# A change to a kernel

A Trainium2 kernel in raw Bass. Each change is traced through the code before it is run; then its result is given, and at the end why.

## The inputs

From the reference program:

~~~python
kernel_name = 'mk_seq_preln_d1_jaxref_r4_8b9ab8'
~~~

The reference program's inputs, by name, type and shape:

~~~text
L0_attn_x: float32 [2, 1024, 512]
L0_attn_Wq: float32 [512, 64]
L0_attn_Wk: float32 [512, 64]
L0_attn_Wv: float32 [512, 128]
L0_attn_Wo: float32 [128, 512]
L0_attn_Wb: float32 [512, 64]
L0_attn_bb: float32 [64]
L0_attn_Wd: float32 [512, 64]
L0_attn_bd: float32 [64]
L0_ffn_w1: float32 [1408, 512]
L0_ffn_w2: float32 [1408, 512]
L0_ffn_w3: float32 [512, 1408]
~~~

## The kernel

This version passes the check below. Parts that the changes do not touch are left out, as marked.

~~~python
import concourse.bass as bass
from concourse import mybir
from contextlib import ExitStack
class Steps:
    def __init__(self):
        self.n = 0
    def next(self):
        self.n += 1
        return self.n
def build_gated_delta_ternary_ffn(nc, x, Wq, Wk, Wv, Wo, Wb, bb, Wd, bd, w1, w2, w3, out):
    f32, f16, u32 = mybir.dt.float32, mybir.dt.float16, mybir.dt.uint32
    ALU, ACT, AX = mybir.AluOpType, mybir.ActivationFunctionType, mybir.AxisListType
    B, T, D = x.shape
    K, V, H = Wq.shape[1], Wv.shape[1], w1.shape[0]
    P = 128
    C = T // P
    DT, HT = D // P, H // P
    G = C // 2
    NL = 7
    FRONT = C
    QUICK = (0, 1, 3)
    GATED = 4
    LN_EPS, Q_EPS = 1e-5, 1e-8
    WN = HT * D
    QU = 4
    SL = WN // QU
    XS = 2048.0
    HS = 64.0
    ROUND = 1.5 * 2.0 ** 23
    QS = 3
# ... lines 31 to 36 left out
    with ctx:
        def sb(name, shape, dt=f32):
            return ctx.enter_context(nc.sbuf_tensor(name, shape, dt))
        def pb(name, dt=f32, n=512):
            return ctx.enter_context(nc.psum_tensor(name, [P, n], dt))
        def sem(name):
            return ctx.enter_context(nc.semaphore(name))
        x_sb = sb("x_sb", [P, B, C, D])
        XT = DT * 512
        w_nat = sb("w_nat", [P, 3 * WN + XT])
        nat = [w_nat[:, at:at + WN] for at in (0, WN + XT, 2 * WN + XT)]
        w12T, w3T = sb("w12T", [P, 2 * DT, H], f16), sb("w3T", [P, HT, D], f16)
        wqk = sb("wqk", [P, DT, 2 * K])
# ... lines 50 to 54 left out
        X = sb("X", [P, NL, 2 * P])
# ... lines 56 to 67 left out
        ident = sb("ident", [P, P])
        ident16 = ident[:, :].bitcast(f16)
        ones = sb("ones", [P, P])
        mask = sb("mask", [P, NL, P // 2])
        sc = sb("sc", [P, B, P])
        abs_part = sb("abs_part", [P, 3, QU])
# ... lines 74 to 80 left out
        GT = sb("GT", [P, P])
        own = sb("own", [P, 2, P])
        batch = sb("batch", [P, B])
        S = sb("S", [P, V])
# ... lines 85 to 93 left out
            def __init__(self, flat):
                self.sp = flat[:, 0:2 * P].rearrange("p (a n) -> p a n", a=2)
                self.e_b, self.e_d, self.z_abs, self.z_pos, self.z_ln, self.u_1 = (
                    flat[:, n * P:(n + 1) * P] for n in range(2, 8))
# ... lines 98 to 101 left out
        bank = [pb(f"ffn{n}") for n in range(3)]
        lev, oc, pd = pb("lev", n=1024), pb("oc", n=1024), pb("pd")
        pab = [lev[:, b * 512:(b + 1) * 512] for b in range(B)]
        pco = [oc[:, b * 512:(b + 1) * 512] for b in range(B)]
        own_at = oc[:, 2 * P:2 * P + B]
        gt_at, upd_at = oc[:, 512 + P:512 + 2 * P], lev[:, 0:P]
        xb_in = [[sem(f"x_in{c}_{b}") for b in range(B)] for c in range(C)]
        var_ready, guess_ready = sem("var_ready"), sem("guess_ready")
# ... lines 110 to 125 left out
        ABS = (slice(0, 2), slice(2, 3))
        ABS_ACT, ABS_ACT_DONE = (3, 4, 5, 6, 7, 8, 9), (5, 7)
# ... lines 128 to 143 left out
        def steady(c):
            return c - len([q for q in QUICK if q < c])
        def kept(c, a, b):
            return store[:, c, a * P:b * P]
        def FG(c, l):
            if l == 0:
                return kept(c, 1, 3)
            return X_odd[:, l - 1, :] if c == 1 else X[:, l - 1, :]
        def F(c, l):
            return FG(c, l)[:, 0:P]
        def Gk(c, l):
            return FG(c, l)[:, P:2 * P]
        def halves(c):
            return xs_odd if c % 2 else xs
        def query_beta(c):
            return store[:, c, :].rearrange("p (a n) -> p a n", n=P)[:, 0:4:3, :]
        def key_decay(c):
            return kept(c, 1, 3).rearrange("p (a n) -> p a n", a=2)
        def half(b):
            return slice(b * K, (b + 1) * K)
        def second(ap, l):
            return ap.rearrange("p (n two h) -> p n two h", two=2, h=2 ** l)[:, :, 1, :]
        def level(ap, l):
            return ap.rearrange("p (n h) -> p n h", h=2 ** l)
        off = [0]
        for l in range(NL):
            off.append(off[-1] + P // 2 ** (l + 1))
        def tot_of(c, l):
            return tot[:, c % 2, off[l - 1]:off[l]]
        def factors(c, l):
            n = P // 2 ** (l + 1)
            at = 2 * (2 * P - P // 2 ** l * 2)
            return tmk[:, c % 2, at:at + 4 * n]
        def scratch(c):
            return (scratch_front if c < GATED else scratch_late)[c % 2]
        def turned(c):
            return xnT[:, c % 2, :, :, :]
        def t_bank(c, b):
            return bank[b]
        def z_bank(c):
            return bank[2]
        def wo_bank(c, b):
            return bank[b] if c == 0 else pab[b]
        def sums_at(which):
            return (lev, pd)[which][:, ABS[which]]
        UNITS = HT + DT
        PE_AFTER = {"levels": (2, 7), "o": (4, 9), "wo": (5, 10)}
        DVE_AFTER = {"chain0": (0, 5), "chain1": (0, 5), "masks": (2, 7), "state": (4, 9),
                     "resid": (5, 11), "norm2": (5, 11), "apply": (6, 12), "xlo": (7, 12)}
        ACT_AFTER = {"gt": (2, 7), "oT": (4, 9), "xhi": (7, 12)}
        POOL_AFTER = {"fetch": (0, 3), "norm2": (6, 11), "xlo": (7, 12)}
# ... lines 195 to 200 left out
        EXPS_AT = {(0, 11): (4, 5), (0, 13): (6,), (1, 12): (7,)}
        GATES_AT = {(0, 11): (4,), (0, 12): (5,), (0, 14): (6,), (1, 13): (7,)}
        R3_CUT = (0, 5 * P, H)
        def stages(after, u):
            return [(s, k) for s in after for k in range(2) if after[s][k] == u]
        def tile(c, b):
            return x_sb[:, b, c, :]
        def xT_tile(c, b):
            at = 2 * (c % 2) + b
            return xT[:, c // 2, :, :, at * P:(at + 1) * P].rearrange("p s t n -> p (s t) n")
        def tiles(ap):
            return ap.rearrange("p (t n) -> p t n", t=DT)
        carried = Steps()
        def carry_wait():
            n = carried.next()
            nc.vector.memset(idle[:, n - 1:n], 0.0)
        block = ctx.enter_context(nc.Block())
        @block.sync
        def _(sp_):
            def load_x(c):
                for b in range(B):
                    sp_.dma_start(x_sb[:, b, c, :], x_v[:, b, c, :]
                                  ).then_inc(xb_in[c][b], 16)
            def load_w(n, h):
                if n < 2:
                    at = slice(0, 6) if h == 0 else slice(6, HT)
                    sp_.dma_start(nat[n].rearrange("p (j c) -> p j c", j=HT)[:, at, :], wn_v[n][:, at, :]
                                  ).then_inc(w_in[n][h], 16)
                else:
                    at = slice(2 * h, 2 * h + 2)
                    sp_.dma_start(nat[2].rearrange("p (t r) -> p t r", t=DT)[:, at, :], w3_v[:, at, :]
                                  ).then_inc(w_in[n][h], 16)
            load_x(0)
# ... lines 234 to 251 left out
            def turn_x(c):
                for b in range(B):
                    sp_.wait_ge((xlo0_ready, xlo1_ready)[b], c + 1)
                    sp_.dma_start_transpose(xT_tile(c, b), halves(c)[:, b, :, :].rearrange("p s n -> p (s n)")
                                            ).then_inc(xT_in, 16)
            def turn_w12(j):
                sp_.wait_ge(quantised12, j + 1)
                sp_.dma_start_transpose(w12T[:, :, j * P:(j + 1) * P],
                                        q12[:, j % QS, :, :].rearrange("p a n -> p (a n)")
                                        ).then_inc(w12_in[j % QS], 16)
            def turn_w3(j):
                sp_.wait_ge(quantised3, j + 1)
                if j == 0:
                    sp_.wait_ge(stored, GATED)
                sp_.dma_start_transpose(w3T[:, j, :].rearrange("p (t n) -> p t n", t=DT), q3[:, j % QS, :]
                                        ).then_inc(w3_in[j % QS], 16)
            def store_y(g, m):
                sp_.wait_ge(y_ready, 4 * g + m + 1)
                sp_.dma_start(out_v[:, m % 2, 2 * g + m // 2, :],
                              x_sb[:, m % 2, 2 * g + m // 2, :]).then_inc(y_stored, 16)
# ... lines 272 to 291 left out
        def _(pool):
            st = Steps()
            def link(ins):
                ins.then_inc(pool_steps, 1)
                pool.wait_ge(pool_steps, st.next())
# ... lines 297 to 302 left out
            def make_masks(levels):
                pool.wait_ge(filled, 1)
                for l in levels:
                    h, n = 2 ** l, P // 2 ** (l + 1)
                    m = level(mask[:, l, :], l)
                    link(nc.gpsimd.affine_select(out=m, in_=level(ones[:, 0:P // 2], l),
                                                     compare_op=ALU.is_ge, fill=0.0, base=0,
                                                     pattern=[[-2 * h, n], [0, h]], channel_multiplier=1))
                    made = nc.gpsimd.affine_select(out=m, in_=m, compare_op=ALU.is_gt, fill=0.0, base=h,
                                                   pattern=[[2 * h, n], [0, h]], channel_multiplier=-1)
                made.then_inc(masks_made, 1)
            def rstd(c, n, mv, rs, scale, after=None):
                var = mv[:, c, :, 1]
                link(nc.gpsimd.tensor_tensor(ve[:, n, :], var, rconst[:, 0, :], ALU.add))
                link(nc.gpsimd.tensor_tensor(rs0[:, n, :], ve[:, n, :], rconst[:, 1, :], ALU.pow))
                link(nc.gpsimd.tensor_tensor(rs1[:, n, 0, :], rs0[:, n, :], rs0[:, n, :], ALU.mult))
                link(nc.gpsimd.tensor_tensor(rs1[:, n, 1, :], rs1[:, n, 0, :], ve[:, n, :], ALU.mult))
                link(nc.gpsimd.tensor_scalar(rs1[:, n, 0, :], rs1[:, n, 1, :], -0.5 * scale, 1.5 * scale,
                                             ALU.mult, ALU.add))
                return nc.gpsimd.tensor_tensor(rs[:, c, :], rs1[:, n, 0, :], rs0[:, n, :], ALU.mult)
            def norm(c):
                pool.wait_ge(stats_ready, steady(c) + 1)
                link(rstd(c, c, mv, rs, 1.0))
                nc.gpsimd.tensor_scalar(shift[:, c:c + 1], mv[:, c, 0, 0:1], rs[:, c, 0:1], -1.0,
                                        ALU.mult, ALU.mult).then_inc(rstd_ready, 1)
# ... lines 328 to 341 left out
            def fetch(c):
                pool.wait_ge(beta_ready, c + 1)
                if c > 1:
                    pool.wait_ge(state_ready, c - 1)
                for l in range(NL):
                    t = (kept(c, 3, 4) if l == 0 else tot_of(c, l)).rearrange("p (n two) -> p n two", two=2)
                    m = factors(c, l).rearrange("p (a n two) -> p a n two", a=2, two=2)
                    prod = nc.gpsimd.tensor_tensor(tot_of(c, l + 1), t[:, :, 0], t[:, :, 1], ALU.mult)
                    if l < NL - 1:
                        prod.then_inc(pool_steps, 1)
                    nc.gpsimd.tensor_copy(m[:, 0, :, 1], t[:, :, 0])
                    turn = nc.gpsimd.tensor_copy(m[:, 1, :, 0], t[:, :, 1])
                    if l < NL - 1:
                        pool.wait_ge(pool_steps, st.next())
                turn.then_inc(factors_ready, 1)
                nc.gpsimd.tensor_tensor(own[:, c % 2, :], kept(c, 0, 1), Gk(c, 0), ALU.mult).then_inc(own_ready, 1)
            def round12(j):
                for n in range(2):
                    at = nat[n][:, j * D:(j + 1) * D]
                    done = nc.gpsimd.tensor_scalar(at, at, inv[:, n:n + 1], ROUND, ALU.mult, ALU.add)
                done.then_inc(pool_rounded12, 1)
            def round3(k):
                t, h = k % DT, k // DT
                at = nat[2][:, t * H + R3_CUT[h]:t * H + R3_CUT[h + 1]]
                nc.gpsimd.tensor_scalar(at, at, inv[:, 2:3], ROUND, ALU.mult, ALU.add).then_inc(pool_rounded3, 1)
            def norm2(c):
                pool.wait_ge(stats2_ready, c + 1)
                rstd(c, C + c, mv2, rs2, XS).then_inc(rstd2_ready, 1)
            def attn(s, c):
                if s == "fetch":
                    fetch(c)
                if s == "norm2":
                    norm2(c)
                if s == "xlo":
                    xlo(c)
            def xlo(c):
                if c > 1:
                    pool.wait_ge(xT_in, 16 * B * (c - 1))
                pool.wait_ge(xhi_ready, B * c + 1)
                nc.gpsimd.tensor_tensor(halves(c)[:, 0, 1, :], xn2[:, 0, :], halves(c)[:, 0, 0, :],
                                        ALU.subtract).then_inc(xlo0_ready, 1)
            make_masks(range(3, NL))
            make_masks(range(1, 3))
            norm(2)
# ... lines 386 to 425 left out
        def _(act):
            st = Steps()
            def link(ins):
                ins.then_inc(act_steps, 1)
                act.wait_ge(act_steps, st.next())
            for b in range(B):
                nc.scalar.dma_start(bias[half(b), 0:1], bb.rearrange("(k o) -> k o", o=1)).then_inc(bias_in, 16)
                nc.scalar.dma_start(bias[half(b), 1:2], bd.rearrange("(k o) -> k o", o=1)).then_inc(bias_in, 16)
            nc.scalar.preload_act_table_set("natural_log_exp_and_others")
            def evacuate_T(c):
                act.wait_ge(tile_T, 2 * c + 1)
                if c > 1:
                    act.wait_ge(v_done, c - 1)
                nc.scalar.activation(turned(c)[:, :, 0, :], tiles(t_bank(c, 0)[:, :]), ACT.Copy
                                     ).then_inc(xnT0_ready, 1)
                act.wait_ge(tile_T, 2 * c + 2)
                nc.scalar.activation(turned(c)[:, :, 1, :], tiles(t_bank(c, 1)[:, :]), ACT.Copy
                                     ).then_inc(xnT1_ready, 1)
            def guess(c):
                for b in range(B):
                    root = rs0[:, c, b:b + 1]
                    act.wait_ge(var_ready, B * QUICK.index(c) + b + 1)
                    link(nc.scalar.activation(root, mv[:, c, b, 1:2], ACT.Ln, bias=rconst[:, 0, 0:1]))
                    nc.scalar.activation(root, root, ACT.Exp, scale=-0.5).then_inc(guess_ready, 1)
            def vcopy(c):
                act.wait_ge(v_done, c + 1)
                nc.scalar.activation(kept(c, 4, 6), pd[:, 0:B * V], ACT.Copy).then_inc(v_stored, 1)
            def apply(c):
                act.wait_ge(rstd_ready, steady(c) + 1)
                if c > 1:
                    act.wait_ge(tile_T, 2 * c - 3)
                nc.scalar.activation(xn[:, c % 2, 0, :], tile(c, 0), ACT.Identity, scale=rs[:, c, 0:1],
                                     bias=shift[:, c:c + 1]).then_inc(xn0_ready, 1)
            def zcopy(c):
                act.wait_ge(proj_done, c + 1)
                z = z_bank(c)[:, :].rearrange("p (a b n) -> p a b n", a=2, b=B)
                for b in range(B):
                    nc.scalar.activation(query_beta(c)[half(b), :, :], z[0:K, :, b, :], ACT.Copy)
                    copied = nc.scalar.activation(key_decay(c)[half(b), :, :], z[K:2 * K, :, b, :], ACT.Copy)
                copied.then_inc(z_copied, 1)
            def exps(c):
                s = scratch(c)
                act.wait_ge(z_copied, c + 1)
                if c > 1:
                    act.wait_ge(stored, c - 1)
                nc.scalar.activation(s.z_abs, kept(c, 2, 3), ACT.Abs, bias=bias[:, 1:2])
                link(nc.scalar.activation(s.e_b, kept(c, 3, 4), ACT.Exp, scale=-1.0, bias=bias[:, 0:1]))
                link(nc.scalar.activation(s.e_d, s.z_abs, ACT.Exp, scale=-1.0))
                nc.scalar.activation(s.z_ln, s.e_d, ACT.Ln, bias=ones[:, 0:1]).then_inc(z_ready, 1)
            def absum(i):
                n, q = i // QU, i % QU
                act.wait_ge(w_in[n][q // 2], 16)
                k = ABS_ACT.index(i)
                if k > 1:
                    act.wait_ge(abs_done, k - 1)
                nc.scalar.activation(abs_out[k % 2], tiles(nat[n][:, q * SL:(q + 1) * SL]), ACT.Abs,
                                     accum_out=abs_part[:, n, q:q + 1]).then_inc(abs_done, 1)
            def sign12(j):
                if j in R12_POOL:
                    act.wait_ge(pool_rounded12, R12_POOL.index(j) + 1)
                else:
                    act.wait_ge(rounded12, j + 1)
                if j >= QS:
                    act.wait_ge(w12_in[j % QS], 16 * (j // QS))
                for n in range(2):
                    done = nc.scalar.activation(q12[:, j % QS, n, :], nat[n][:, j * D:(j + 1) * D], ACT.Sign,
                                                bias=unround[:, 0:1])
                done.then_inc(quantised12, 1)
            def sign3(j):
                if j < 5:
                    act.wait_ge(rounded3, DT)
                else:
                    act.wait_ge(pool_rounded3, DT)
                if j == 0:
                    act.wait_ge(xT_in, 16 * B * 2)
                if j >= QS:
                    act.wait_ge(w3_in[j % QS], 16 * (j // QS))
                nc.scalar.activation(tiles(q3[:, j % QS, :]),
                                     nat[2].rearrange("p (t r) -> p t r", t=DT)[:, :, j * P:(j + 1) * P], ACT.Sign,
                                     bias=unround[:, 0:1]).then_inc(quantised3, 1)
# ... lines 506 to 611 left out
        def _(dve):
            st = Steps()
            def link(ins):
                ins.then_inc(dve_steps, 1)
                dve.wait_ge(dve_steps, st.next())
            def statistics(c, stats, mv, out_sem):
                carry_wait()
                for b in range(B):
                    done = nc.vector.bn_stats(stats[:, c, b, :], tile(c, b))
                link(done)
                carry_wait()
                for b in range(B):
                    done = nc.vector.bn_aggr(mv[:, c, b, :], stats[:, c, b, :])
                done.then_inc(out_sem, 1)
            def quick_stats(c):
                for b in range(B):
                    dve.wait_ge(xb_in[c][b], 16)
                    carry_wait()
                    link(nc.vector.bn_stats(stats[:, c, b, :], tile(c, b)))
                    carry_wait()
                    nc.vector.bn_aggr(mv[:, c, b, :], stats[:, c, b, :]).then_inc(var_ready, 1)
            def quick_apply(c):
                for b in range(B):
                    guess, scaled, root = rs0[:, c, b:b + 1], rs1[:, c, 0, b:b + 1], rs1[:, c, 1, b:b + 1]
                    dve.wait_ge(guess_ready, B * QUICK.index(c) + b + 1)
                    link(nc.vector.scalar_tensor_tensor(scaled, mv[:, c, b, 1:2], LN_EPS, guess, ALU.add, ALU.mult))
                    link(nc.vector.scalar_tensor_tensor(root, scaled, -0.5, guess, ALU.mult, ALU.mult))
                    link(nc.vector.scalar_tensor_tensor(rs[:, c, b:b + 1], root, 1.5, guess, ALU.add, ALU.mult))
                    if c > 1:
                        dve.wait_ge(tile_T, 2 * c - 3 + b)
                    nc.vector.tensor_scalar(xn[:, c % 2, b, :], tile(c, b), mv[:, c, b, 0:1], rs[:, c, b:b + 1],
                                            ALU.subtract, ALU.mult).then_inc((xn0_ready, xn1_ready)[b], 1)
            def mean_var(c):
                for b in range(B):
                    dve.wait_ge(xb_in[c][b], 16)
                statistics(c, stats, mv, stats_ready)
            def apply(c):
                dve.wait_ge(rstd_ready, steady(c) + 1)
                if c > 1:
                    dve.wait_ge(tile_T, 2 * c - 2)
                nc.vector.tensor_scalar(xn[:, c % 2, 1, :], tile(c, 1), mv[:, c, 1, 0:1], rs[:, c, 1:2],
                                        ALU.subtract, ALU.mult).then_inc(xn1_ready, 1)
            def gates(c):
                s = scratch(c)
                dve.wait_ge(z_ready, c + 1)
                nc.vector.tensor_scalar(s.u_1, s.e_d, 1.0, -1.0, ALU.add, ALU.add).then_inc(u_ready, 1)
                link(nc.vector.tensor_scalar(s.e_b, s.e_b, 1.0, None, ALU.add))
                nc.vector.reciprocal(kept(c, 3, 4), s.e_b).then_inc(beta_ready, 1)
            def absum(i):
                n, q = i // QU, i % QU
                dve.wait_ge(w_in[n][q // 2], 16)
                return nc.vector.tensor_reduce(abs_part[:, n, q:q + 1], nat[n][:, q * SL:(q + 1) * SL], AX.X,
                                               ALU.add, apply_absolute_value=True)
            def sum_up(which):
                dve.wait_ge(abs_done, ABS_ACT_DONE[which])
                nc.vector.tensor_reduce(abs_sum[:, ABS[which]], abs_part[:, ABS[which], :], AX.X,
                                        ALU.add).then_inc(abs_summed, 1)
            def steps(which):
                dve.wait_ge(sums_spread, which + 1)
                link(nc.vector.tensor_scalar(gamma[:, ABS[which]], sums_at(which), 1.0 / (H * D), Q_EPS,
                                             ALU.mult, ALU.add))
                nc.vector.reciprocal(inv[:, ABS[which]], gamma[:, ABS[which]]).then_inc(steps_done, 1)
                dve.wait_ge(steps_done, which + 1)
            def round12(j):
                for n in range(2):
                    at = nat[n][:, j * D:(j + 1) * D]
                    done = nc.vector.tensor_scalar(at, at, inv[:, n:n + 1], ROUND, ALU.mult, ALU.add)
                done.then_inc(rounded12, 1)
            def round3(k):
                t, h = k % DT, k // DT
                at = nat[2][:, t * H + R3_CUT[h]:t * H + R3_CUT[h + 1]]
                nc.vector.tensor_scalar(at, at, inv[:, 2:3], ROUND, ALU.mult, ALU.add).then_inc(rounded3, 1)
            def chain(c, levels):
                for l in levels:
                    n, h = P // 2 ** (l + 1), 2 ** l
                    step = nc.vector.tensor_tensor(
                        FG(c, l + 1).rearrange("p (n h) -> p n h", h=h),
                        FG(c, l).rearrange("p (n h) -> p n h", h=h),
                        factors(c, l).unsqueeze(2).broadcast_to([P, 4 * n, h]), ALU.mult)
                    if l < NL - 1:
                        link(step)
                    else:
                        step.then_inc(chain_ready, 1)
            def attn(s, c):
                if s == "chain0":
                    dve.wait_ge(factors_ready, c + 1)
                    dve.wait_ge(stored, c + 1)
                    if c > 1:
                        dve.wait_ge(o_done, c)
                    chain(c, range(0, 4))
                if s == "chain1":
                    chain(c, range(4, NL))
                if s == "masks":
                    dve.wait_ge(levels_done, c + 1)
                    if c == 0:
                        dve.wait_ge(masks_made, 3)
                    else:
                        dve.wait_ge(o_done, c)
                    scores = lev[:, :].rearrange("p (b n) -> p b n", b=B)
                    for l in range(NL):
                        n, h = P // 2 ** (l + 1), 2 ** l
                        link(nc.vector.copy_predicated(
                            sc[:, :, :].rearrange("p b (n two h) -> p b n two h", two=2, h=h)[:, :, :, 1, :],
                            level(mask[:, l, :], l).unsqueeze(1).broadcast_to([P, B, n, h]).bitcast(u32),
                            scores[:, :, l * K:(l + 1) * K].rearrange("p b (n h) -> p b n h", h=h)))
                    if c < C - 1:
                        dve.wait_ge(gt_ready, c + 1)
                    nc.vector.copy_predicated(
                        sc[:, :, :], ident[:, :].unsqueeze(1).broadcast_to([P, B, P]).bitcast(u32),
                        own_at.unsqueeze(2).broadcast_to([P, B, P])).then_inc(scores_ready, 1)
                if s == "state" and c < C - 1:
                    dve.wait_ge(o_done, c + 1)
                    for b in range(B):
                        if c == 0:
                            done = nc.vector.tensor_copy(S[half(b), :], upd_at[half(b), :])
                        else:
                            done = nc.vector.scalar_tensor_tensor(
                                S[half(b), :], S[half(b), :], tot_of(c, NL)[half(b), :], upd_at[half(b), :],
                                ALU.mult, ALU.add)
                    done.then_inc(state_ready, 1)
                if s == "resid":
                    dve.wait_ge(attn_done, c + 1)
                    for b in range(B):
                        done = nc.vector.tensor_tensor(tile(c, b), tile(c, b), wo_bank(c, b)[:, :], ALU.add)
                    done.then_inc(resid_ready, 1)
                if s == "norm2":
                    dve.wait_ge(resid_ready, c + 1)
                    statistics(c, stats2, mv2, stats2_ready)
                if s == "apply":
                    dve.wait_ge(rstd2_ready, c + 1)
                    if c > 0:
                        dve.wait_ge(xhi_ready, B * c)
                        dve.wait_ge(xlo0_ready, c)
                        dve.wait_ge(xlo1_ready, c)
                    for b in range(B):
                        nc.vector.tensor_scalar(xn2[:, b, :], tile(c, b), mv2[:, c, b, 0:1], rs2[:, c, b:b + 1],
                                                ALU.subtract, ALU.mult).then_inc(xn2_ready, 1)
                if s == "xlo":
                    if c > 1:
                        dve.wait_ge(xT_in, 16 * B * (c - 1))
                    dve.wait_ge(xhi_ready, B * c + 2)
                    nc.vector.tensor_tensor(halves(c)[:, 1, 1, :], xn2[:, 1, :], halves(c)[:, 1, 0, :],
                                            ALU.subtract).then_inc(xlo1_ready, 1)
            nc.vector.memset(unround[:, :], -ROUND)
            for b in range(B):
                nc.vector.memset(batch[half(b), b:b + 1], 1.0)
                nc.vector.memset(batch[half(1 - b), b:b + 1], 0.0)
            nc.vector.memset(sc[:, :, :], 0.0)
            nc.vector.memset(tmk[:, :, :], 1.0)
            nc.vector.memset(ones[:, :], 1.0).then_inc(filled, 1)
            quick_stats(0)
            quick_apply(0)
            quick_stats(1)
            quick_apply(1)
            mean_var(2)
            quick_stats(3)
            gates(0)
            apply(2)
            quick_apply(3)
            absum(0)
            mean_var(4)
            gates(1)
            attn("chain0", 0)
            attn("chain1", 0)
            absum(1)
            attn("masks", 0)
            apply(4)
            attn("chain0", 1)
            attn("chain1", 1)
            attn("state", 0)
            link(absum(2))
            mean_var(5)
            attn("masks", 1)
            attn("resid", 0)
            apply(5)
            attn("norm2", 0)
            attn("state", 1)
            mean_var(6)
            attn("resid", 1)
            sum_up(0)
            attn("apply", 0)
            apply(6)
            steps(0)
            attn("norm2", 1)
            mean_var(7)
            attn("xlo", 0)
            round12(0)
            attn("apply", 1)
            apply(7)
            attn("xlo", 1)
            round12(1)
            gates(2)
            round12(2)
            round12(3)
            round12(4)
            absum(10)
            link(absum(11))
            round12(5)
            round12(6)
            sum_up(1)
            gates(3)
            def group(g):
                for u in range(UNITS):
                    if u < HT:
                        dve.wait_ge(up_done, g * HT + u + 1)
                        dve.wait_ge(sig_ready, g * HT + u + 1)
                        if g * HT + u > 1:
                            dve.wait_ge(hi_ready, g * HT + u - 1)
                            dve.wait_ge(lo_ready, g * HT + u - 1)
                        nc.vector.scalar_tensor_tensor(hid32[:, u % 2, :], bank[(2 * u + 1) % 3][:, :],
                                                       HS / XS, sig[:, u % 2, :], ALU.mult,
                                                       ALU.mult).then_inc(hid_ready, 1)
                    if 1 <= u <= HT:
                        dve.wait_ge(hi_ready, g * HT + u)
                        nc.vector.tensor_tensor(hid[:, 1, u - 1, :], hid32[:, (u - 1) % 2, :],
                                                hid[:, 0, u - 1, :], ALU.subtract).then_inc(lo_ready, 1)
                    if u >= HT and g < G - 1:
                        for s, k in stages(DVE_AFTER, u):
                            attn(s, 2 * g + 2 + k)
                    if u >= HT:
                        m = u - HT
                        dve.wait_ge(down_done, g * DT + m + 1)
                        y = tile(2 * g + m // 2, m % 2)
                        nc.vector.scalar_tensor_tensor(y, bank[(2 * HT + m) % 3][:, :], 1.0 / HS, y, ALU.mult,
                                                       ALU.add).then_inc(y_ready, 1)
                    for c in GATES_AT.get((g, u), ()):
                        gates(c)
                    if u < HT and g < G - 1:
                        for s, k in stages(DVE_AFTER, u):
                            attn(s, 2 * g + 2 + k)
                    if g == 0:
                        for j in R12_AT.get(u, ()):
                            round12(j)
                        if u == 1:
                            steps(1)
                        for k in R3_AT.get(u, ()):
                            round3(k)
            for g in range(G):
                group(g)
        @block.tensor
        def _(pe):
            pe.wait_ge(consts, 1)
            def transposes(c, b):
                pe.wait_ge((xn0_ready, xn1_ready)[b], c + 1)
                if c > 0:
                    pe.wait_ge((xnT0_ready, xnT1_ready)[b], c)
                for t in range(DT):
                    done = nc.tensor.transpose(t_bank(c, b)[:, t * P:(t + 1) * P], xn[:, c % 2, b, t * P:(t + 1) * P],
                                               ident[:, :])
                done.then_inc(tile_T, 1)
            def project_z(c):
                pe.wait_ge(xnT0_ready, c + 1)
                pe.wait_ge(xnT1_ready, c + 1)
                if c > 0:
                    pe.wait_ge(z_copied, c)
                for a, w in enumerate((wqk, wbd)):
                    for t in range(DT):
                        done = nc.tensor.matmul(z_bank(c)[:, a * 256:(a + 1) * 256], w[:, t, :],
                                                turned(c)[:, t, :, :], start=t == 0, stop=t == DT - 1)
                done.then_inc(proj_done, 1)
            def project_v(c, batches=range(B)):
                if c > 0:
                    pe.wait_ge(v_stored, c)
                for b in batches:
                    for t in range(DT):
                        done = nc.tensor.matmul(pd[:, b * V:(b + 1) * V], turned(c)[:, t, b, :], wv[:, t, :],
                                                start=t == 0, stop=t == DT - 1)
                if b == B - 1:
                    done.then_inc(v_done, 1)
            def spread(which):
                pe.wait_ge(abs_summed, which + 1)
                pe.wait_ge((resid_ready, v_stored)[which], (2, FRONT)[which])
                nc.tensor.matmul(sums_at(which), ones[:, :], abs_sum[:, ABS[which]], start=True, stop=True
                                 ).then_inc(sums_spread, 1)
            def attn(s, c):
                if s == "levels":
                    pe.wait_ge(chain_ready, c + 1)
                    if c > 0:
                        pe.wait_ge(state_ready, c)
                        pe.wait_ge(oT_ready, c)
                        if c > 1:
                            pe.wait_ge(resid_ready, c)
                    for l in range(NL):
                        for b in range(B):
                            nc.tensor.matmul(pab[b][:, l * K:(l + 1) * K], Gk(c, l)[half(b), :],
                                             second(F(c, l)[half(b), :], l), start=True, stop=True)
                    pe.wait_ge(own_ready, c + 1)
                    done = nc.tensor.matmul(own_at, own[:, c % 2, :], batch[:, :], start=True, stop=True)
                    if c < C - 1:
                        done = nc.tensor.transpose(gt_at, Gk(c, NL), ident[:, :])
                    done.then_inc(levels_done, 1)
                if s == "o":
                    pe.wait_ge(scores_ready, c + 1)
                    if c > 0:
                        pe.wait_ge(state_ready, c)
                        for b in range(B):
                            nc.tensor.matmul(pco[b][:, 0:P], S[half(b), :], F(c, NL)[half(b), :],
                                             start=True, stop=False)
                    for b in range(B):
                        done = nc.tensor.matmul(pco[b][:, 0:P], kept(c, 4 + b, 5 + b), sc[:, b, :],
                                                start=c == 0, stop=True)
                    if c < C - 1:
                        pe.wait_ge(gt_ready, c + 1)
                        for b in range(B):
                            done = nc.tensor.matmul(upd_at[half(b), :], GT[:, half(b)], kept(c, 4 + b, 5 + b),
                                                    start=True, stop=True)
                    done.then_inc(o_done, 1)
                if s == "wo":
                    pe.wait_ge(oT_ready, c + 1)
                    if c > 0:
                        pe.wait_ge(state_ready, min(c + 1, C - 1))
                    else:
                        pe.wait_ge(xnT0_ready, 5)
                        pe.wait_ge(xnT1_ready, 5)
                    for b in range(B):
                        done = nc.tensor.matmul(wo_bank(c, b)[:, :], oT[:, b, :], wo[:, :], start=True, stop=True)
                    done.then_inc(attn_done, 1)
            def turn(c):
                for b in range(B):
                    transposes(c, b)
            def keep_warm(count):
                for _ in range(count):
                    nc.tensor.matmul(lev[:, 512:512 + 2 * P], ident16[:, 0:P], ident16[:, 0:2 * P], start=True, stop=True)
            keep_warm(36)
            turn(0)
            keep_warm(4)
            pe.wait_ge(weights_in, 16 * 4)
            project_z(0)
            pe.wait_ge(wv_in, 16)
            project_v(0, (0,))
            turn(1)
            project_v(0, (1,))
            project_z(1)
            turn(2)
            project_v(1)
            project_z(2)
            turn(3)
            project_v(2)
            attn("levels", 0)
            project_z(3)
            attn("o", 0)
            turn(4)
            project_v(3)
            attn("levels", 1)
            pe.wait_ge(wo_in, 16)
            attn("wo", 0)
            project_z(4)
            attn("o", 1)
            pe.wait_ge(resid_ready, 1)
            turn(5)
            attn("wo", 1)
            project_v(4)
            spread(0)
            project_z(5)
            turn(6)
            project_v(5)
            project_z(6)
            turn(7)
            project_v(6)
            project_z(7)
            project_v(7)
            def bank_free(g, n):
                m = n - 3
                if m < 0:
                    if n < 2 and g > 0:
                        pe.wait_ge(y_ready, g * DT - 1 + n)
                    return
                if m < 2 * HT:
                    pe.wait_ge(hid_ready if m % 2 else sig_ready, g * HT + m // 2 + 1)
                else:
                    pe.wait_ge(y_ready, g * DT + m - 2 * HT + 1)
            def group(g):
                pe.wait_ge(xT_in, 64 * g + 64)
                for u in range(UNITS):
                    if u < HT:
                        if g == 0:
                            pe.wait_ge(w12_in[u % QS], 16 * (u // QS + 1))
                        for a in range(2):
                            n = 2 * u + a
                            bank_free(g, n)
                            if g == 0 and n == 2:
                                pe.wait_ge(z_copied, FRONT)
                            for t in range(DT):
                                for part in range(2):
                                    done = nc.tensor.matmul(
                                        bank[n % 3][:, :], w12T[:, a * DT + t, u * P:(u + 1) * P],
                                        xT[:, g, part, t, :],
                                        start=t == 0 and part == 0, stop=t == DT - 1 and part == 1)
                            done.then_inc((gate_done, up_done)[a], 1)
                    else:
                        m = u - HT
                        bank_free(g, 2 * HT + m)
                        for part in range(2):
                            for j in range(HT):
                                if m == 0:
                                    pe.wait_ge((hi_ready, lo_ready)[part], g * HT + j + 1)
                                    if g == 0 and part == 0:
                                        pe.wait_ge(w3_in[j % QS], 16 * (j // QS + 1))
                                done = nc.tensor.matmul(bank[(2 * HT + m) % 3][:, :],
                                                        hid[:, part, j, m * P:(m + 1) * P], w3T[:, j, :],
                                                        start=part == 0 and j == 0,
                                                        stop=part == 1 and j == HT - 1)
                        done.then_inc(down_done, 1)
                    if g < G - 1:
                        for s, k in stages(PE_AFTER, u):
                            attn(s, 2 * g + 2 + k)
                    if g == 0 and u == 0:
                        spread(1)
            for g in range(G):
                group(g)
_INS = ['L0_attn_x', 'L0_attn_Wq', 'L0_attn_Wk', 'L0_attn_Wv', 'L0_attn_Wo', 'L0_attn_Wb', 'L0_attn_bb',
        'L0_attn_Wd', 'L0_attn_bd', 'L0_ffn_w1', 'L0_ffn_w2', 'L0_ffn_w3']
def kernel(**inputs):
    import numpy as _np
    import concourse.bacc as _bacc
    from concourse import mybir as _mybir
    from concourse.bass_utils import run_bass_kernel_spmd as _run
    nc = _bacc.Bacc("TRN2", target_bir_lowering=False, num_devices=1,
                    dynamic_dma_scratch_size=1024)
    arrays, args = {}, []
    for name in _INS:
        a = _np.ascontiguousarray(inputs[name])
        arrays[f"in_{name}_dram"] = a
        args.append(nc.dram_tensor(f"in_{name}_dram", a.shape, _mybir.dt.from_np(a.dtype),
                                   kind="ExternalInput").ap())
    x = inputs['L0_attn_x']
    out = nc.dram_tensor("out_0_dram", x.shape, _mybir.dt.float32, kind="ExternalOutput").ap()
    build_gated_delta_ternary_ffn(nc, *args, out)
    r = _run(nc, [arrays], core_ids=[0])
    return r.results[0]["out_0_dram"]
~~~

## The check

Each version is built for the chip and then run in the instruction-level simulator with its race detector on. The run must end, and the outputs must be finite and agree with the reference within bounds. A version can fail by a data race, a semaphore race, a deadlock, NaN or inf, wrong values, a read of memory that it has not written, or a refusal by the build. The simulator fills memory that was never written with NaN and refuses most reads of bytes that still belong to an earlier tile.

## Change 1, to the kernel above

~~~diff
--- before.py
+++ after.py
@@ -891,10 +891,15 @@
                         pe.wait_ge(oT_ready, c)
                         if c > 1:
                             pe.wait_ge(resid_ready, c)
-                    for l in range(NL):
-                        for b in range(B):
-                            nc.tensor.matmul(pab[b][:, l * K:(l + 1) * K], Gk(c, l)[half(b), :],
-                                             second(F(c, l)[half(b), :], l), start=True, stop=True)
+                    for l in range(NL - 1):
+                        for a in range(2):
+                            for b in range(B):
+                                nc.tensor.matmul(pab[b][half(a), l * K + a * K // 2:l * K + (a + 1) * K // 2],
+                                                 Gk(c, l)[half(b), half(a)],
+                                                 second(F(c, l)[half(b), half(a)], l), start=True, stop=True)
+                    for b in range(B):
+                        nc.tensor.matmul(pab[b][:, (NL - 1) * K:NL * K], Gk(c, NL - 1)[half(b), :],
+                                         second(F(c, NL - 1)[half(b), :], NL - 1), start=True, stop=True)
                     pe.wait_ge(own_ready, c + 1)
                     done = nc.tensor.matmul(own_at, own[:, c % 2, :], batch[:, :], start=True, stop=True)
                     if c < C - 1:
@@ -930,8 +935,9 @@
                 for b in range(B):
                     transposes(c, b)
             def keep_warm(count):
-                for _ in range(count):
-                    nc.tensor.matmul(lev[:, 512:512 + 2 * P], ident16[:, 0:P], ident16[:, 0:2 * P], start=True, stop=True)
+                for n in range(count):
+                    at = n % 4 * 2 * P
+                    nc.tensor.matmul(lev[:, at:at + 2 * P], ident16[:, 0:P], ident16[:, 0:2 * P], start=True, stop=True)
             keep_warm(36)
             turn(0)
             keep_warm(4)
~~~

### Trace

1. The diff, hunk by hunk.
 - `attn("levels", c)` on the tensor queue: levels 0 to 5 become two matmuls per batch, indexed by `a`. Stationary `Gk(c, l)[half(b), half(a)]`, moving half of the query columns, output `pab[b][half(a), l*K + a*K//2 : ...]`, so half the partitions and 32 columns.
 - Level 6 (`NL - 1`) keeps the old full form, in a separate loop over `b`.
 - `keep_warm`: the output moves from `lev[:, 512:768]` to `lev[:, at:at + 256]`, `at = n % 4 * 256`, over both banks of `lev`. No semaphore changes.

2. Sizes. `half(b)` spans `K` partitions and `S[half(b), :]` is used for both batches of a 128-partition tensor, so K = 64 and B = 2. `a * K // 2` parses as `(a*64)//2` = 0, 32; the end is 32, 64. At l = 0 the columns are 0:32 and 32:64, at l = 3 192:224 and 224:256, at l = 5 320:352 and 352:384. Level 6 takes 384:448. The 64-column slots of the old layout are refilled without overlap, each inside one 2 KiB bank.

3. Moving operand shape. `second(F[half(b), half(a)], l)` sees 64 columns and splits them as n, 2, h with h = 2^l. At l = 0: n = 32, h = 1; l = 3: n = 4, h = 8; l = 5: n = 1, h = 32. Each gives 32 columns, matching the output. At l = 6, 64 columns could not be split with h = 64, and that level keeps the full 128 columns. Shapes agree.

4. Does column order match the old one? The old column index of query block n, offset r is n*h + r. Half a starts at n = a*64/(2h), hence at column a*32, which is where the new output goes. The result stands on partitions `half(a)`, the key indices of `Gk` columns `half(a)`. Every computed entry equals the old one.

5. Are the dropped entries needed? The dropped ones are keys in half 1-a against queries in half a, for l ≤ 5. `make_masks` keeps p - 2h*n ≥ 0 and h + 2h*n - p > 0, so p lies in [2hn, 2hn + h). With 2h ≤ 64 the pair n lies wholly inside one 64-half: l = 5, n = 1 gives p in 64..95 and columns 32..63, which is half 1; l = 0, n = 31 gives p = 62 and column 31, half 0. The mask is zero on all dropped blocks. Level 6 has p in 0..63 and all 64 columns, and still gets its full matmul.

6. The DVE nevertheless reads the dropped blocks: `copy_predicated` takes `scores[:, :, l*K:(l+1)*K]` on all partitions. Are these bytes written before `masks(0)`? In the new `keep_warm(36)`, n = 0, 1, 2, 3 write columns 0:256, 256:512, 512:768, 768:1024, and n = 35 again 768:1024; each quarter gets nine writes over 128 partitions. `keep_warm(4)` repeats all four. The blocks read, columns 0:384 and 512:896, are covered. Had the warmers stayed at 512:768, bank 0 off-diagonals would have been unwritten.

7. Are the values finite? `ident16` is an fp16 view of the fp32 identity: 1.0 is 0x3F800000, halves 0x0000 and 0x3F80 = 1.875. Products are 0 or about 3.5. `pe.wait_ge(consts, 1)` precedes, as for the old warmers; operands did not change. Even if a predicated read looked at the value, nothing NaN is there.

8. Ordering of that write against the read. `masks(0)` waits `levels_done >= 1`, incremented by the last instruction of `levels(0)`. The Trainium skill's TensorE page says MATMULs start and end in program order, so the increment also covers the warmers. Later off-diagonal contents: `upd_at` writes `lev[:, 0:128]`, `wo` for c > 0 fills all of `pab[b]`, `spread(0)` writes `lev[:, 0:2]`. All are finite PE results issued before the next `levels`, so the next `levels_done` covers them too. The stale values are never copied into `sc`, whose zeros come from `nc.vector.memset(sc[:, :, :], 0.0)`.

9. Does the warmer now collide with another user of `lev` bank 0? Both calls stand before `project_z(0)`. The printed readers of `lev` are masks, state, resid and steps, all behind later semaphores. Lines 506 to 611 are left out; the printed names show no early use of `lev`.

10. Row tiles sharing a bank. The PSUM page warns that two row tiles must not write one bank at once. Row tile b = 0 writes `pab[0]`, bank 0; b = 1 writes `pab[1]`, bank 1. For one b, the a = 0 and a = 1 outputs use the same row tile and different column tiles, which that page allows. The added instructions alternate banks as before, with level 6 likewise. The following `own_at` matmul is in `oc`.

11. Operand legality. Stationary [64, 64] starts at partition 0 or 64, output starts at 0 or 64: tile (64b, 64a). The TensorE page accepts starts at 0/32/64/96, and the advanced page names 64×64 tiles. Existing code already uses 64-row input and, in `upd_at[half(b), :]`, a 64-partition output at 64. Both operands keep their dtype.

12. Accumulation bits. Every new matmul has `start=True, stop=True`. A start clears bits in the written quadrants of the bank, never data, so finished columns survive. No open group lives in `lev`: `o` accumulates in `pco`, in `oc`.

13. Write-after-read in `lev`. The waits at the head of `levels` are untouched (`state_ready`, `oT_ready`, `resid_ready`), and the new writes are a subset of the old. `done` is still set by the `own_at` matmul or the transpose, so increment counts stay the same.

14. Weighing: no fault found. The riskiest access is the masked read of unwritten off-diagonal blocks in `masks(0)`; `at = n % 4 * 2 * P` closes it, with the zero mask keeping the values out of `sc`. Some doubt remains over builder handling of 64×64 fp32 tiles. The forecast is a pass.

Verdict before the run: it passes the check (chance of passing: 89 in 100).

### Result

The version passed the check. It also gave the right result on a Trainium2 chip.

## Why change 1 passed

A near version read memory that it had not written, or went out of bounds:

~~~text
RuntimeError: Attempt to read data for psum tensor lev (id: 4) accessed memory that's partially uninitialized
~~~

From that version to this one:

~~~diff
--- before.py
+++ after.py
@@ -936,6 +936,7 @@
                     transposes(c, b)
             def keep_warm(count):
-                for _ in range(count):
-                    nc.tensor.matmul(lev[:, 512:512 + 2 * P], ident16[:, 0:P], ident16[:, 0:2 * P], start=True, stop=True)
+                for n in range(count):
+                    at = n % 4 * 2 * P
+                    nc.tensor.matmul(lev[:, at:at + 2 * P], ident16[:, 0:P], ident16[:, 0:2 * P], start=True, stop=True)
             keep_warm(36)
             turn(0)
~~~

The weak point is the DVE read in `masks(0)`. `copy_predicated` takes `scores[:, :, l * K:(l + 1) * K]` on all 128 partitions, while the tensor queue now writes only the two diagonal 64 by 32 blocks for levels 0 to 5. The zero mask keeps the other blocks out of `sc`, but the operand is still read.

`at = n % 4 * 2 * P` keeps this right: `keep_warm(36)` covers `lev[:, 0:1024]` nine times, on all partitions, with finite products. Issued earlier on the same queue, these writes are covered by `levels_done`, because the Trainium skill's TensorE page says matmuls complete in program order.

The near version differs only there: its warmers wrote just columns 512:768. The off-diagonal blocks of levels 0 to 5 in columns 0:384, and of levels 4 and 5 in columns 768:896, had no writer before `masks(0)`. The message names `lev` as "partially uninitialized". It does not name the reader; the level 0 `copy_predicated` is the likely one. The rule is the check's own: a masked operand must still have been written.

The trace in hindsight. The forecast was right. Step 6 decided it, with steps 5, 7 and 8: zero mask on the dropped blocks, all four quarters written, finite values, and the order through `levels_done`. 

Step 6 names only bank 0 as exposed without the new warmers; columns 768:896 of bank 1, levels 4 and 5, were exposed too. Step 9 rested partly on left-out lines, and step 2 inferred K = 64 from `half(b)`.

The result settles step 14's doubt: the build took the 64 by 64 fp32 tiles, and the chip run gave the right result. Whether the near version would harm a chip run is not run; its unwritten blocks fall under a zero mask.

To carry over. When matmuls are narrowed because a mask discards part of their output, check that the masked reader's whole PSUM operand still has an earlier finite writer, column range by column range in every bank.
